# A change to a kernel

A Trainium2 kernel in Tile. Each change is traced through the code before it is run; then its result is given, and at the end why.

## The inputs

From the reference program:

~~~python
kernel_name = 'mk_seq_preln_d4_jaxref_r8_f74b08'
~~~

The reference program's inputs, by name, type and shape:

~~~text
L0_attn_hidden_states: float32 [8, 512, 128]
L0_attn_Wq: float32 [128, 128]
L0_attn_bq: float32 [128]
L0_attn_Wk: float32 [128, 128]
L0_attn_bk: float32 [128]
L0_attn_Wv: float32 [128, 128]
L0_attn_bv: float32 [128]
L0_attn_Wo: float32 [128, 128]
L0_attn_bo: float32 [128]
L0_ffn_w_gate: float32 [352, 128]
L0_ffn_w_up: float32 [352, 128]
L0_ffn_w_down: float32 [128, 352]
L1_attn_Wq: float32 [128, 128]
L1_attn_Aq: float32 [128, 8]
L1_attn_Bq: float32 [8, 128]
L1_attn_Wk: float32 [128, 128]
L1_attn_Ak: float32 [128, 8]
L1_attn_Bk: float32 [8, 128]
L1_attn_Wv: float32 [128, 128]
L1_attn_Av: float32 [128, 8]
L1_attn_Bv: float32 [8, 128]
L1_attn_Wp: float32 [128, 128]
L1_ffn_w1_w: float32 [512, 128]
L1_ffn_w1_s: float32 [512]
L1_ffn_w2_w: float32 [512, 128]
L1_ffn_w2_s: float32 [512]
L1_ffn_h1_w: float32 [512, 512]
L1_ffn_h1_s: float32 [512]
L1_ffn_h2_w: float32 [512, 512]
L1_ffn_h2_s: float32 [512]
L1_ffn_w3_w: float32 [128, 512]
L1_ffn_w3_s: float32 [128]
L2_attn_W_qkv: float32 [384, 128]
L2_ffn_W_r: float32 [128, 128]
L2_ffn_W_k: float32 [128, 128]
L2_ffn_W_v: float32 [128, 128]
L2_ffn_mu_r: float32 [128]
L2_ffn_mu_k: float32 [128]
L3_attn_W_in: float32 [512, 128]
L3_attn_conv_w: float32 [256, 1, 4]
L3_attn_conv_b: float32 [256]
L3_attn_W_x: float32 [32, 256]
L3_attn_B_log: float32 [256, 16]
L3_attn_W_out: float32 [128, 256]
L3_attn_ln_g: float32 [128]
L3_attn_ln_b: float32 [128]
L3_ffn_W_Q: float32 [128, 128]
L3_ffn_W_K: float32 [128, 128]
L3_ffn_W_O: float32 [128, 128]
L3_ffn_W_inv: float32 [128, 128]
L3_ffn_V_fwd: float32 [8, 128, 64]
L3_ffn_W_fwd: float32 [8, 128, 64]
L3_ffn_U_fwd: float32 [8, 128, 64]
L3_ffn_b_fwd: float32 [8, 128]
L3_ffn_V_inv: float32 [8, 128, 64]
L3_ffn_W_inv_exp: float32 [8, 128, 64]
L3_ffn_U_inv: float32 [8, 128, 64]
L3_ffn_b_inv: float32 [8, 128]
L3_ffn_router_w1: float32 [128, 128]
L3_ffn_router_b1: float32 [128]
L3_ffn_router_w2: float32 [8, 128]
L3_ffn_router_b2: float32 [8]
L3_ffn_alpha_bi: float32 []
L3_ffn_expert_bias: float32 [8]
~~~

## The kernel

This version passes the check below. Parts that the changes do not touch are left out, as marked.

~~~python
import math
from contextlib import ExitStack
import concourse.bass as bass
import concourse.tile as tile
from concourse import mybir
from concourse._compat import with_exitstack
from concourse.masks import make_causal_mask, make_identity
F32 = mybir.dt.float32
BF16 = mybir.dt.bfloat16
U32 = mybir.dt.uint32
F32R = mybir.dt.float32r
ENG = mybir.EngineType
ENGINES = {ENG.PE, ENG.Activation, ENG.DVE, ENG.Pool, ENG.SP}
# ... lines 14 to 17 left out
P = 128
B, T, D = 8, 512, 128
NT = T // P
# ... lines 21 to 23 left out
MROW = 31
CROW = 8
R1, R2 = 62, 64
I_FFN = 352
NBLK_I = I_FFN // 16
KCH = ((0, 128), (128, 128), (256, 96))
# ... lines 30 to 37 stand in the diff
    for k in ap.shape[1:]:
        n *= k
    return n
class Engine:
    def __init__(self, plan, key, engine):
        self._plan, self._key, self._engine = plan, key, engine
    def __getattr__(self, op):
        emit = getattr(self._engine, op)
        def call(*args, **kw):
            self._plan.enter(self._key, op, args, kw)
            return emit(*args, **kw)
        return call
class Pieces:
    def __init__(self, plan, tiles):
        self.plan, self.free = plan, list(tiles)
    def ready(self, n):
        if len(self.free) < n:
            return None
        return sorted(self.plan.idle(t) for t in self.free)[n - 1] if n else 0.0
    def take(self):
        t = min(self.free, key=self.plan.idle)
        self.free.remove(t)
        return t
    def give(self, *ts):
        self.free.extend(ts)
class Banks:
    def __init__(self, plan, pairs):
        self.plan, self.pairs = plan, pairs
        self.free = [[True, True] for _ in pairs]
# ... lines 67 to 69 left out
    def options(self):
        out = [(sum(f), self.plan.idle(self._bank(i, h)), i, h) for i, f in enumerate(self.free) for h in range(2) if f[h]]
        return sorted(out)
    def ready(self, n):
        o = self.options()
        return sorted(x[1] for x in o)[n - 1] if len(o) >= n else None
    def pair_ready(self, n):
        o = sorted(self.plan.idle(self.pairs[i]) for i, f in enumerate(self.free) if all(f))
# ... lines 78 to 88 stand in the diff
        return bank
    def take_pair(self):
        i = min((i for i, f in enumerate(self.free) if all(f)), key=lambda i: self.plan.idle(self.pairs[i]))
        self.free[i] = [False, False]
        self.where[id(self.pairs[i])] = (i, None, self.pairs[i])
        return self.pairs[i]
    def give(self, *ts):
        for t in ts:
            i, h, _ = self.where.pop(id(t))
            if h is None:
                self.free[i] = [True, True]
            else:
                self.free[i][h] = True
class Plan:
    TABLES = {AF.Exp: "exp", AF.Tanh: "exp", AF.Gelu: "gelu"}
# ... lines 104 to 113 stand in the diff
            first = (ap.offset % 1024) // 512
            return [(name, h) for h in range(first, 2 if _free(ap) > 512 else first + 1)]
        return [name]
    def idle(self, ap):
# ... lines 118 to 183 stand in the diff
                self.tiles[k] = (w, max(r, end))
# ... lines 185 to 226 stand in the diff
            if what == "pair":
                r = self.pools["bank"].pair_ready(n)
            elif what == "spare":
                r = 0.0 if len(self.pools["slot"].free) >= (n() if callable(n) else n) else None
            else:
                r = self.pools[what].ready(n)
# ... lines 233 to 239 stand in the diff
            first = None
            for s in self.streams:
                t = self.begins(s)
                if t is None:
                    continue
                if s[4] is None:
                    best = s
                    break
                key = s[4][0]
                lag = t - self.t[key]
                first = t if first is None else min(first, t)
            if best is None:
                ready = [(self.begins(s), s[1], i, s) for i, s in enumerate(self.streams)]
                ready = [r for r in ready if r[0] is not None]
                assert ready, [(s[0], s[4] and (s[4][0], s[4][2]), s[3] - self.done) for s in self.streams]
                first = min(r[0] for r in ready)
                best = min((r for r in ready if r[0] <= first + 0.15), key=lambda r: (r[1], r[0], r[2]))[3]
            self.cur = best[0]
            try:
                best[4] = next(best[2])
# ... lines 260 to 267 stand in the diff
    pe, act, dve = Engine(plan, PE, tc.nc.tensor), Engine(plan, ACT, tc.nc.scalar), Engine(plan, DVE, tc.nc.vector)
    pool, sp = Engine(plan, POOL, tc.nc.gpsimd), Engine(plan, SP, tc.nc.sync)
    fixed = ctx.enter_context(tc.tile_pool(name="fixed", bufs=1))
# ... lines 271 to 274 left out
    def const(shape, name, dtype=F32):
        return fixed.tile(shape, dtype, name=name, tag=name)
    slots = plan.pools["slot"] = Pieces(plan, [const([P, T], f"s{i}") for i in range(N_SLOTS)])
    banks = plan.pools["bank"] = Banks(
        plan, [psum.tile([P, 2, 512], F32, tag=f"pair{i}", name=f"pair{i}_") for i in range(4)]
    )
    idle_a = const([P, P], "idle_a", BF16)
    idle_b = const([P, T], "idle_b", BF16)
    opened = []
    def fill(n):
# ... lines 285 to 287 left out
        if o:
            _, _, i, h = max(o, key=lambda x: x[1])
# ... lines 290 to 299 left out
    plan.filler = fill
# ... lines 301 to 308 left out
    x_in = d["x"].rearrange("(b t p) d -> b p t d", b=B, p=P)
    x_out = out.rearrange("(b t p) d -> b p t d", b=B, p=P)
    xs = [const([P, NT, D], f"x{b}") for b in range(B)]
# ... lines 312 to 315 left out
    def load(engine, dst, pack, *fields):
        off = layout[pack][fields[0]][0]
        end = sum(layout[pack][fields[-1]])
        rows = d[pack].shape[0]
        engine.dma_start(out=dst[0:rows, 0 : end - off], in_=d[pack][:, off:end])
# ... lines 321 to 330 left out
    sp.dma_start(out=xs[0], in_=x_in[0])
# ... lines 332 to 334 left out
    rows_t = const([P, n_rows], "rows")
# ... lines 336 to 339 left out
    def moments(src, name, eps=1e-5):
# ... lines 341 to 350 left out
    def normalized(src, nm, engine, spare=0):
        yield need(DVE, src, slot=1, spare=spare)
# ... lines 353 to 360 left out
    def transposed(src, spare=0):
        yield need(PE, src, bank=1, slot=1, spare=spare)
        ps, dst = banks.take(), slots.take()
# ... lines 364 to 368 left out
    def normal_transposed(src, nm, engine, spare=0):
        xn = yield from normalized(src, nm, engine, spare)
# ... lines 371 to 373 left out
    def evacuate(dst, ps, scale=None):
        if plan.t[ACT] <= plan.t[DVE]:
            act.activation(dst, ps, AF.Copy if scale is None else AF.Identity, **({} if scale is None else {"scale": scale}))
        elif scale is None:
# ... lines 378 to 382 left out
    def add_to_x(b, ps):
        dve.tensor_tensor(xs[b], tokens(ps), xs[b], ALU.add)
    qs = [const([P, 4, T], f"q{i}", F32R) for i in range(3)]
    ks = [const([P, 4, T], f"k{i}", F32R) for i in range(3)]
    vas = [const([P, NT, 8, 3, 16], f"va{i}") for i in range(2)]
    spread = {(n, i): dram.tile([P, 4, T], F32R, tag=f"m{n}{i}", name=f"m{n}{i}") for n in "qk" for i in range(2)}
    layers = {}
    place = {e: n for n, e in enumerate(ORDER)}
    rows_in = [None] * 3
    xTs, sums_of = {}, {}
    prepared, arrived, left = set(), set(), set()
    def const_rows(engine, dst, row, src):
        n = src.shape[0]
        for j in range(2):
            at = 64 * j + row
            engine.dma_start(out=raw(dst[at : at + n]), in_=raw(src.unsqueeze(1).to_broadcast([n, 4, T])))
    def strip(va, tj, h):
        return va[:, tj, h // 2, h % 2 : h % 2 + 2, :].rearrange("p c v -> p (c v)")
    def prep(e):
# ... lines 402 to 409 stand in the diff
        for which, scale in (("q", 1.0 / math.sqrt(DH)), ("k", 1.0)):
            yield need(PE, xT, bank=1, slot=3)
            ps, f, hi, lo = banks.take(), slots.take(), slots.take(), slots.take()
            pe.matmul(ps, lhsT=L[f"w{which}"], rhs=xT, start=True, stop=True)
            if L[f"b{which}"] is None:
                act.mul(f, ps, scale)
            else:
                act.activation(f, ps, AF.Identity, bias=L[f"b{which}"], scale=scale)
# ... lines 418 to 421 left out
            yield need(SP, hi, lo)
            m = spread[which, place[e] % 2]
            for i, c in enumerate((hi, lo)):
                dst = m[:, i::2, :] if which == "q" else m[:, 2 * i : 2 * i + 2, :]
# ... lines 426 to 431 stand in the diff
            m, dst = spread[which, i // 2 % 2], bufs[i % 3]
            yield need(SP, m, when=lambda: e in prepared and (i < 3 or i - 3 in left))
            kind = (e // B, hb if e // B == 1 else 0)
            if which == "q" and rows_in[i % 3] != kind:
                rows_in[i % 3] = kind
                layers[e // B]["rows"](i % 3, hb)
            v = raw(m.rearrange("(x j y e) c t -> j (e c) x y t", x=2, j=2, y=4))
            for j in range(2):
                sp.dma_start(out=raw(dst[64 * j : 64 * j + 32]), in_=v[j][:, hb])
        arrived.add(i)
    def project_values(e):
        L, xT, va = layers[e // B], xTs.pop(e), vas[place[e] % 2]
        yield need(PE, xT, bank=1)
        psv = banks.take()
        for t in range(NT):
            pe.matmul(psv[:, t * D : (t + 1) * D], lhsT=xT[:, t * P : (t + 1) * P], rhs=L["wv"], start=True, stop=True)
        act.copy(va[:, :, :, 0:3:2, 0:DH], psv.rearrange("p (t x s e) -> p t x s e", t=NT, s=2, e=DH))
        banks.give(psv)
        slots.give(xT)
        if e >= B:
            return
        yield need(PE, va, bank=1, slot=1)
        psu, vs = banks.take(), slots.take()
        for tj in range(NT):
            for x in range(4):
                c = tj * P + 32 * x
                pe.matmul(
                    psu[32 * x : 32 * x + 32, 0:P], lhsT=w("l0a", "later")[:, c : c + 32],
                    rhs=va[:, tj, x // 2 : 8 : 2, x % 2 : x % 2 + 2, :].rearrange("p g c v -> p g (c v)"),
                    start=tj == 0, stop=tj == NT - 1, skip_group_check=True,
                )
        dve.tensor_tensor(
            vs.rearrange("p (g x c) -> p g x c", g=NG, x=4),
            psu[:, 0:P].rearrange("p (g c) -> p g c", g=NG).unsqueeze(2).to_broadcast([P, NG, 4, 32]),
            w("l0a", "own").rearrange("p (g x) -> p g x", g=NG).unsqueeze(3).to_broadcast([P, NG, 4, 32]), ALU.mult,
        )
        banks.give(psu)
        sums_of[e] = vs
    def shift(i):
        e, hb = ORDER[i // 2], i % 2
        kind = e // B
        causal, tri = kind < 2, kind == 1
        L, nm = layers[kind], f"a{i}"
        q, k = qs[i % 3], ks[i % 3]
        mx = small.tile([P, NT, 2, 4], F32, tag="mx", name=f"mx_{nm}", bufs=3)
        for ti in range(NT):
# ... lines 478 to 484 stand in the diff
                    for j in range(2):
                        rows = slice(64 * j, 64 * j + R1)
                        pe.matmul(
                            sc[:, j, gi, :], lhsT=q[rows, p0 + gi, ti * P : (ti + 1) * P],
                            rhs=k[rows, p0 + gi, 0:n], start=gi == 0, stop=not tri and gi == ng - 1,
                            skip_group_check=tri or ng > 1,
# ... lines 491 to 501 stand in the diff
                banks.give(pair)
        m2 = mx.rearrange("p t j x -> p t (j x)")
        if kind == 0:
# ... lines 505 to 507 left out
        yield need(PE, m2, bank=1, slot=2)
        ps, m0, m1 = banks.take(), slots.take(), slots.take()
# ... lines 510 to 515 left out
        yield need(SP, m1)
        for j in range(2):
            for c in range(2):
                at = 64 * j + R1 + c
                sp.dma_start(out=raw(q[at : at + 1]), in_=(m0, m1)[c][4 * j : 4 * j + 4])
        slots.give(m0, m1)
    contexts = {}
    def values(i):
        e, hb = ORDER[i // 2], i % 2
        kind, b = divmod(e, B)
        block, causal, tri = kind == 0, kind < 2, kind == 1
        L, va = layers[kind], vas[i // 2 % 2]
        q, k = qs[i % 3], ks[i % 3]
        if hb == 0:
            yield need(ACT, slot=1)
            contexts[e] = slots.take()
        vs = sums_of.get(e)
        def add(u, j, lhsT, rhs, i0, first, last):
            r = 32 * (2 * j + u)
            pe.matmul(av[r : r + 32, i0:T], lhsT=lhsT, rhs=rhs, start=first, stop=last, skip_group_check=True)
        def sums(s, tj, et):
            i0 = P * tj if causal else 0
            for u in range(2):
                for j in range(2):
                    add(
                        u, j, strip(va, tj, 8 * hb + 4 * j + 2 * u + s), et[2 * u + j][:, i0:T], i0,
                        s == 0 and tj == 0, not block and s == 1 and tj == NT - 1,
                    )
            slots.give(*et)
            if s == 0 and tj == 0:
                opened.append(av)
        av, last = None, None
        for s in range(2):
            for tj in range(NT):
# ... lines 550 to 556 stand in the diff
                        rows = slice(64 * j, 64 * j + R2)
                        pe.matmul(
                            ps[:, i0:T], lhsT=k[rows, p, tj * P : (tj + 1) * P], rhs=q[rows, p, i0:T],
                            start=True, stop=not tri, skip_group_check=tri,
# ... lines 561 to 570 stand in the diff
                        t = slots.take()
                        act.activation(t[:, i0:T], ps[:, i0:T], AF.Exp)
                        et.append(t)
                    banks.give(*pair)
                if av is None:
# ... lines 576 to 588 stand in the diff
                    pe.matmul(ps, lhsT=L["vkeys"][rows, n, :], rhs=q[rows, n, :], start=n == 0, stop=n == 3)
                act.activation(ev, ps, AF.Exp)
# ... lines 591 to 601 stand in the diff
                    for j in range(2):
                        h = 8 * hb + 4 * j + 2 * u + s
                        strip4 = v4[:, h // 2, 2 * (h % 2) : 2 * (h % 2) + 2, :].rearrange("p c v -> p (c v)")
                        add(u, j, strip4, evs[j], 0, False, s == 1)
            slots.give(*evs)
            if hb:
# ... lines 608 to 614 stand in the diff
        act.copy(cT, av)
        banks.give(av)
        yield need(PE, cT, bank=1)
        ps = banks.take()
# ... lines 619 to 623 left out
        rc = small.tile([P, NT, 8, 1], F32, tag="rc", name=f"rc_a{e}_{hb}", bufs=3)
        dve.reciprocal(rc, pv[:, :, :, DH : DH + 1])
        dve.tensor_tensor(
            cx.rearrange("p (t h e) -> p t h e", t=NT, h=NH)[:, :, 8 * hb : 8 * hb + 8, :], pv[:, :, :, 0:DH],
            rc.to_broadcast([P, NT, 8, DH]), ALU.mult,
        )
        banks.give(ps)
    def whole(e, cx):
        kind, b = divmod(e, B)
        wo = layers[kind]["wo"]
        if wo is None:
            yield need(POOL, cx)
            pool.tensor_tensor(xs[b], tokens(cx), xs[b], ALU.add)
            slots.give(cx)
            return
        cT = yield from transposed(cx)
        slots.give(cx)
        yield need(PE, cT, bank=1)
        ps = banks.take()
        for t in range(NT):
            pe.matmul(ps[:, t * D : (t + 1) * D], lhsT=cT[:, t * P : (t + 1) * P], rhs=wo, start=True, stop=True)
        slots.give(cT)
        yield need(DVE, ps)
        add_to_x(b, ps)
        banks.give(ps)
# ... lines 649 to 656 stand in the diff
            dve.tensor_copy(st[0:16].bitcast(F32R), st[0:16])
            act.dma_start(out=raw(r16[i]), in_=st[0:16])
            slots.give(st)
        stage = slots.take()
        dve.memset(stage[0:2], 1.0)
# ... lines 662 to 673 stand in the diff
    def block_rows(i, h):
        const_rows(sp, qs[i], 32, r16[0])
        const_rows(sp, ks[i], 32, r16[1])
    def causal_rows(i, h):
        const_rows(sp, qs[i], 32, r16[2])
        const_rows(sp, ks[i], 32, r16[3])
        for c in range(2):
            for j in range(2):
                sp.dma_start(
                    out=raw(ks[i][64 * j + 32 + c : 64 * j + 33 + c]),
                    in_=raw(al[c, 8 * j + 4 * h : 8 * j + 4 * h + 4, :]),
                )
    def full_rows(i, h):
        const_rows(sp, qs[i], 32, r16[4])
    def block_tables():
# ... lines 689 to 691 left out
        for n in ("bq", "bk"):
            bc = const([P, 1], f"{n}c")
# ... lines 694 to 696 left out
            biases.append(bc)
        bq = const([P, 1], "bqs")
        dve.tensor_scalar(bq, biases[0], 1.0 / math.sqrt(DH), None, ALU.mult)
        x_bias = const([P, D], "x_bias")
        vkeys = parts(shared, 4)
        layers[0] = dict(
            wq=w("l0a", "WqT"), wk=w("l0a", "WkT"), wv=w("l0a", "WvT"), wo=w("l0a", "WoT"), bq=bq, bk=biases[1],
            x_bias=x_bias, vkeys=vkeys, rows=block_rows, engine=pool,
        )
# ... lines 706 to 712 stand in the diff
        yield need(DVE, bvc, slot=1)
        bvb = slots.take()[:, 0:P]
        dve.tensor_copy(bvb, bvc.to_broadcast([P, P]))
        yield need(PE, bvb, w("l0a", "WoT"), rows_t, bank=1)
        psb = banks.take()
        pe.matmul(psb[:, 0:D], lhsT=bvb, rhs=w("l0a", "WoT"), start=True, stop=True)
        dve.tensor_tensor(layers[0]["x_bias"], psb[:, 0:D], row("bo"), ALU.add)
        banks.give(psb)
    def block_keys():
        yield need(SP, slot=2)
        freed[0] = [wa]
        own, later = const([P, NH + 1], "own"), slots.take()
        freed[0].append(later)
# ... lines 726 to 746 stand in the diff
        load(sp, lw, "l1a", "WqT", "WkT", "WvT", "WpT")
        load(sp, lo, "lora", "Bq", "Aq", "Bk")
        load(sp, lo2, "lora", "Ak", "Bv", "Av")
        merged = {}
        for i, n in enumerate("qkv"):
            yield need(PE, lw, lo, lo2, bank=1)
            ps = banks.take()
            pe.matmul(ps[:, 0:D], lhsT=w("lora", f"B{n}"), rhs=w("lora", f"A{n}"), start=True, stop=True)
# ... lines 755 to 759 left out
        yield need(POOL, slot=2)
        st, st2 = slots.take(), slots.take()
        off = layout["l1a"]
        slope = const([NH, 1], "slope")
        for j in range(2):
            for p in range(8):
                h4, hm = 2 * (p // 4) + j, p % 4
                col = off["slope"][0] + h4
                sp.dma_start(
                    out=slope[8 * j + p : 8 * j + p + 1], in_=d["l1a"][32 * hm + CROW : 32 * hm + CROW + 1, col : col + 1]
# ... lines 770 to 772 left out
        sp.dma_start(out=ramp, in_=d["l1a"][CROW, col : col + T].partition_broadcast(NH))
# ... lines 774 to 778 left out
        sp.dma_start(out=raw(al[0]), in_=high)
        sp.dma_start(out=raw(al[1]), in_=ramp)
        n64 = T // 64
        for i, cuts in enumerate((((128, -64, 1, 0.0), (-65, 64, -1, 0.0)), ((-65, 64, -1, -BIG),))):
            yield need(POOL, st2)
# ... lines 784 to 793 left out
            sp.dma_start(out=raw(r16[2 + i]), in_=late)
        slots.give(st, st2)
        tri = const([P, 3, P], "tri", BF16)
        make_identity(tc.nc, tri[:, 0, :])
        make_causal_mask(tc.nc, tri[:, 1, :], -BIG)
        pool.memset(tri[:, 2, :], 0.0)
        pool.affine_select(
            out=tri[:, 2, :], in_=tri[:, 2, :], compare_op=ALU.is_ge, fill=-BIG, base=0, pattern=[[1, P]],
# ... lines 802 to 814 stand in the diff
        lw, wm = slots.take(), slots.take()
        load(sp, lw, "l2a", "WqkvT")
        pool.memset(wm[0:16], 0.0)
        sp.dma_start(out=raw(r16[4]), in_=wm[0:16])
        yield need(POOL, lw)
        qkv = w("l2a", "WqkvT").rearrange("p (h s e) -> p h s e", h=NH, s=3)
        ws = []
        for i in range(3):
            t = wm[:, i * D : (i + 1) * D]
            pool.tensor_copy(t.rearrange("p (h e) -> p h e", h=NH), qkv[:, :, i, :])
            ws.append(t)
        slots.give(lw)
        layers[2] = dict(
            wq=ws[0], wk=ws[1], wv=ws[2], wo=None, bq=None, bk=None, x_bias=None, rows=full_rows, engine=pool,
# ... lines 829 to 831 left out
    def fp4_begin(src, amax, spare):
        nb = amax.shape[-1]
        n = 16 * nb
        yield need(ACT, src, slot=2, spare=spare)
# ... lines 836 to 842 left out
    def fp4_scales(amax, nm):
# ... lines 844 to 847 left out
        sc, rem, step = per_block("sc"), per_block("rem"), per_block("step")
# ... lines 849 to 867 left out
        yield need(DVE, mag, slot=2, spare=spare)
# ... lines 869 to 884 left out
    def fp4(src, nb, nm, spare=4):
        amax = amax_tile(nm, nb)
        mag, sign = yield from fp4_begin(src, amax, spare)
        sc, rs = yield from fp4_scales(amax, nm)
# ... lines 889 to 891 left out
        yield need(SP, slot=3)
# ... lines 893 to 907 left out
        yield need(SP, slot=1, spare=8)
        nat = slots.take()
        sp.dma_start(out=nat[:, 0:I_FFN], in_=d["l0f"][:, off + 6 * D : off + 6 * D + I_FFN])
        wq = yield from fp4(nat, NBLK_I, "wd")
        yield need(PE, wq, bank=1)
        ps = banks.take()
# ... lines 914 to 919 left out
    def fp4_ffn(b):
# ... lines 921 to 926 left out
        amax, found, done, scales = amax_tile(f"h{nm}", 4 * NBLK_I), {}, {}, []
        def at(ap, c):
# ... lines 929 to 969 left out
        def last():
# ... lines 971 to 993 left out
    tern = {}
    def ternary_weights():
# ... lines 996 to 1005 left out
        sc = const([P, 16], "tscales")
# ... lines 1007 to 1055 left out
        ps = banks.take()
# ... lines 1057 to 1095 left out
        yield need(PE, bl, t, bank=1)
        ps = banks.take()
# ... lines 1098 to 1101 left out
        yield need(PE, bl, bank=1, slot=1)
        ps, mix = banks.take(), slots.take()
# ... lines 1104 to 1112 left out
        yield need(POOL, slot=2, spare=8)
# ... lines 1114 to 1131 left out
        yield need(PE, sm, bank=1, slot=1)
        ps, nat = banks.take(), slots.take()
# ... lines 1134 to 1139 left out
        yield need(SP, slot=1)
# ... lines 1141 to 1172 left out
        yield need(SP, slot=3, spare=7)
# ... lines 1174 to 1181 left out
        sp.dma_start(out=st[0:16, 0:P], in_=d["r16"][:, bo : bo + P])
# ... lines 1183 to 1186 left out
        yield need(PE, st, bank=1)
        ps = banks.take()
# ... lines 1189 to 1191 left out
        yield need(PE, st, bank=1)
        ps = banks.take()
# ... lines 1194 to 1223 left out
        yield need(PE, mixed[0], bank=1, slot=1)
# ... lines 1225 to 1232 left out
        yield need(PE, mixed[1], bank=1, slot=1)
# ... lines 1234 to 1240 left out
        yield need(PE, kr, bank=1)
# ... lines 1242 to 1323 left out
    def experts(b):
        nm = f"m{b}"
        xT = yield from normal_transposed(xs[b], nm, pool, first_of("out", b, 2, 9))
        yield need(DVE, xT, slot=1)
# ... lines 1328 to 1370 left out
        yield need(POOL, ex, slot=1)
# ... lines 1372 to 1376 left out
        yield need(PE, e4, bank=1, rw=1)
        ps, rw = banks.take(), rws.take()
# ... lines 1379 to 1385 left out
        yield need(PE, rw, bank=1)
# ... lines 1387 to 1390 left out
        def up(br, c, pr, last):
            for t in range(NT):
                pe.matmul(
                    acc[:, t * D : (t + 1) * D], lhsT=pr[:, t * P : (t + 1) * P],
                    rhs=late["us"][br][:, c * D : (c + 1) * D], start=False, stop=last, skip_group_check=True,
                )
            slots.give(pr)
        for t in range(NT):
            pe.matmul(
                acc[:, t * D : (t + 1) * D], lhsT=rw[:, t * P : (t + 1) * P], rhs=bb,
                start=t == 0, stop=False, skip_group_check=True,
            )
        opened.append(acc)
        for br in range(2):
            for c in range(4):
                cs = slice(c * P, (c + 1) * P)
# ... lines 1407 to 1412 left out
                ps = banks.take()
                pe.matmul(ps, lhsT=late["vw"]["q", br][:, cs], rhs=xT, start=True, stop=True)
# ... lines 1415 to 1421 stand in the diff
                banks.give(ps)
                if waiting is not None:
# ... lines 1424 to 1427 left out
        rws.give(rw)
        yield need(PE, waiting[2])
        opened[:] = [t for t in opened if t is not acc]
# ... lines 1431 to 1433 left out
        banks.give(acc)
        yield need(SP, xs[b])
# ... lines 1436 to 1443 stand in the diff
    plan.add("fullw", 9, full_tables(), after=["att10"])
    plan.add("latew", 9, late_weights(), after=["fullw", "tern4"])
    plan.add("expertw", 9, expert_weights(), after=["latew", "tern7"])
# ... lines 1447 to 1457 stand in the diff
            after.append(f"prep{ORDER[n - 1]}")
# ... lines 1459 to 1464 stand in the diff
        for i in (2 * n, 2 * n + 1):
            plan.add(f"arr{i}", 0, arrive(i), [f"arr{i - 1}"] if i else ["tables"])
            plan.add(f"shift{i}", 4, shift(i), [f"prep{e}", "keys"] + ([f"shift{i - 1}"] if i else []))
            plan.add(f"values{i}", 3, values(i), [f"shift{i}", f"pv{n}"] + ([f"values{i - 1}"] if i else []))
    for b in range(B):
        plan.add(f"quant{b}", 20 + b, fp4_ffn(b), [f"att{b}", "fp4w"] + ([f"quant{b - 1}"] if b else []))
        plan.add(f"tern{b}", 30 + b, ternary_ffn(b), [f"att{B + b}", "ternw"] + ([f"tern{b - 2}"] if b > 1 else []))
        plan.add(f"mix{b}", 40 + 3 * b, channel_mix(b), [f"att{2 * B + b}", "latew"])
# ... lines 1473 to 1475 left out
def _laid_out(i):
    import numpy as np
    f = np.float32
    def chunks(a):
        return a.reshape(-1, P, a.shape[1]).transpose(1, 0, 2).reshape(P, -1)
    def cols(v):
# ... lines 1482 to 1568 left out
    rows = {
# ... lines 1570 to 1598 left out
~~~

## The check

Each version is built for the chip and then run in the instruction-level simulator with its race detector on. The run must end, and the outputs must be finite and agree with the reference within bounds. A version can fail by a data race, a semaphore race, a deadlock, NaN or inf, wrong values, a read of memory that it has not written, or a refusal by the build. The simulator fills memory that was never written with NaN and refuses most reads of bytes that still belong to an earlier tile. Tile gives a tile its slot at its first write; tiles of one tag take their slots in the order in which the code first writes them, while other ready work may be reordered; a deadlock over slots is found when the kernel is built.

## Change 1, to the kernel above

~~~diff
--- before.py
+++ after.py
@@ -30,8 +30,9 @@
 N_SLOTS = 54
 ROUND_HALVES = 1.5 * 2.0**22
 ORDER = tuple(range(3 * B))
-CYCLE = 1 / 2400
-SPELL, ENOUGH, FILLS = 3.4, 0.6, (512, 256, 128)
+CYCLE, LOAD, DRAIN = 1 / 2400, 0.1, 0.1
+WINDOW, BUSY, ENOUGH = 3.413, 0.375, 0.5
+FILLS, SPARE = (512, 256, 128), 0.5
 PE, ACT, DVE, POOL, SP = "PE", "ACT", "DVE", "POOL", "SP"
 def _free(ap):
     n = 1
@@ -78,11 +79,8 @@
         return o[n - 1] if len(o) >= n else None
     def take(self):
         o = self.options()
-        t0 = min(x[1] for x in o)
-        now = max(self.plan.t[PE], t0) + 0.2
-        for _, t, i, h in o:
-            if t <= now:
-                break
+        early = [x for x in o if x[1] <= self.plan.t[PE] - 0.3]
+        _, _, i, h = early[0] if early else min(o, key=lambda x: x[1])
         self.free[i][h] = False
         bank = self._bank(i, h)
         self.where[id(bank)] = (i, h, bank)
@@ -104,10 +102,11 @@
     def __init__(self):
         self.t = {k: 0.0 for k in (PE, ACT, DVE, POOL, SP)}
         self.dma, self.table = 0.0, None
-        self.tiles = {}
+        self.tiles, self.others = {}, {}
         self.pools = {}
         self.streams, self.done = [], set()
-        self.work, self.load, self.filler = [], 0.0, None
+        self.began, self.tiling, self.group = 0.0, (P, P), [None, 0.0, 0]
+        self.loads, self.work, self.warm, self.filler = {}, [], [], None
     def keys(self, ap):
         name = ap.name
         if name.startswith("pair"):
@@ -118,66 +117,65 @@
         return max(max(self.tiles.get(k, (0.0, 0.0))) for k in self.keys(ap))
     def written(self, ap):
         return max(self.tiles.get(k, (0.0, 0.0))[0] for k in self.keys(ap))
-    def cost(self, key, op, out, ins, kw, args):
+    def cost(self, key, op, out, ins):
         n = _free(out)
-        if key == PE:
-            if op == "transpose":
-                return 0.17
-            dt = kw["lhsT"].dtype
-            if dt == F32R:
-                return 0.043 + 0.25e-3 * n
-            if dt == BF16:
-                return 0.03 + 0.25e-3 * n
-            if out.shape[0] <= 32:
-                return 0.035 + 0.415e-3 * n
-            return 0.02 + 1.67e-3 * n
+        bank = any(a.name.startswith("pair") for a in ins)
         if key == ACT:
-            return 0.19 + 0.82e-3 * n
+            return (0.052 if ins[0].name.startswith("pair") else 0.092) + 0.834e-3 * n, 0.125
         if key == DVE:
             if op == "tensor_reduce":
-                return 0.12 + 1.08e-3 * _free(ins[0])
+                return 0.065 + 1.04e-3 * _free(ins[0]), 0.082
             if op == "bn_stats":
-                return 0.27
+                return 0.2, 0.07
             if op == "bn_aggr":
-                return 0.18
+                return 0.1, 0.09
             if op == "reciprocal":
-                return 0.33
+                return 0.24 + 4e-3 * min(n, 32), 0.03
             if op in ("tensor_scalar", "tensor_copy", "memset"):
-                return 0.2 + (1.03e-3 if ins and ins[0].name.startswith("pair") else 0.62e-3) * n
+                return (0.13 + 1.045e-3 * n if bank else max(0.14, 0.06 + 0.6e-3 * n)), 0.085
             if op == "tensor_tensor_scan":
-                return 0.2 + 2.1e-3 * n
-            return 0.2 + 0.98e-3 * n
+                return 0.07 + 2.1e-3 * n, 0.08
+            return 0.09 + 1.05e-3 * n, 0.085
         if op in ("tensor_copy", "memset"):
-            return 0.1 + 1.0e-3 * n
+            return 0.1 + 1.0e-3 * n, 0.08
         if op == "tensor_scalar":
-            return 0.25 + (4.3e-3 if n == 128 else 1.2e-3) * n
-        return (0.3 if n > 4 else 0.9) + 1.9e-3 * n
+            return (0.78 if n == 128 else 0.31 + 2.3e-3 * n), 0.05
+        if op == "tensor_tensor":
+            return (1.14 if n <= 4 else 0.3 + 1.75e-3 * n), 0.05
+        return 1.0, 0.1
     def enter(self, key, op, args, kw):
         aps = [a for a in args if hasattr(a, "offset")] + [v for k, v in kw.items() if k not in ("out",) and hasattr(v, "offset")]
         out = kw["out"] if "out" in kw else aps.pop(0)
-        start = self.t[key]
+        start = 0.0
         for a in aps:
             start = max(start, self.written(a))
-        if not (key == PE and op == "matmul" and kw.get("start") is not True):
+        dma = op == "dma_start"
+        if key == PE or dma:
+            start = max([start] + [self.others.get((k, dma), 0.0) for k in self.keys(out)])
+        else:
             start = max(start, self.idle(out))
-        if op == "dma_start":
-            self.t[key] = start + 0.45
-            n = 4.0 * _free(out) * out.shape[0]
-            self.dma = max(self.dma, start + 0.5) + n / 245e3
+        if key == PE:
+            end = self.array(op, start, _free(out), kw.get("lhsT"))
+        elif op == "dma_start":
+            start = max(start, self.t[key])
+            self.t[key] = start + 0.5
+            self.dma = max(self.dma, start + 0.5) + 4.0 * _free(out) * out.shape[0] / 245e3
             end = self.dma + 1.6
         else:
-            d = self.cost(key, op, out, aps, kw, args)
-            if key == PE:
-                start = self.keep_busy(start)
-                self.worked(start + d, self.array_time(op, out, kw))
+            start = max(start, self.t[key])
             if key == ACT:
                 func = [v for v in list(args) + list(kw.values()) if isinstance(v, AF) and v in self.TABLES]
                 if func and self.TABLES[func[0]] != self.table:
                     self.table = self.TABLES[func[0]]
-                    d += 1.28
-            end = start + d
-            self.t[key] = end
-            end += 0.12
+                    start += 1.28
+            issue, rest = self.cost(key, op, out, aps)
+            self.t[key] = start + issue
+            end = start + issue + rest + 0.05
+        for a in aps + [out]:
+            for k in self.keys(a):
+                for d in (False, True):
+                    if not (dma if d else key == PE):
+                        self.others[k, d] = max(self.others.get((k, d), 0.0), end)
         for a in aps:
             for k in self.keys(a):
                 w, r = self.tiles.get(k, (0.0, 0.0))
@@ -185,42 +183,70 @@
         for k in self.keys(out):
             w, r = self.tiles.get(k, (0.0, 0.0))
             self.tiles[k] = (max(w, end), r)
-    def array_time(self, op, out, kw):
-        n = _free(out)
-        if op == "transpose":
-            return 2 * n * CYCLE
-        lhsT = kw["lhsT"]
-        passes = 4 if lhsT.dtype == F32 else 1
-        return passes * n * CYCLE * lhsT.shape[0] / P * min(_free(lhsT), P) / P
-    def worked(self, end, a):
-        self.work.append((end, a))
-        self.load += a
-        while self.work[0][0] < end - SPELL:
-            self.load -= self.work.pop(0)[1]
-    def keep_busy(self, start):
-        while self.filler is not None and start - self.t[PE] > FILLS[-1] * CYCLE + 0.03:
-            n = next(n for n in FILLS if n * CYCLE + 0.03 < start - self.t[PE])
-            at = self.t[PE] + n * CYCLE + 0.03
-            while self.work and self.work[0][0] < at - SPELL:
-                self.load -= self.work.pop(0)[1]
-            if self.load >= ENOUGH * SPELL:
-                self.t[PE] = min(start, max(self.t[PE] + 0.05, self.work[0][0] + SPELL - (at - self.t[PE]) + 0.001))
+    def array(self, op, ready, n, lhsT):
+        rows, cols = (P, P) if lhsT is None else (lhsT.shape[0], _free(lhsT))
+        full = lhsT is not None and lhsT.dtype == F32
+        tiling = (P if rows > 64 else 64, P if cols > 64 else 64 if cols > 32 else 32)
+        key = (n, full, tiling)
+        if key == self.group[0] and self.group[2] < P * P // (tiling[0] * tiling[1]):
+            begin = max(self.group[1], ready + LOAD)
+            self.group[2] += 1
+        else:
+            begin = self.earliest(ready, tiling)
+            begin = max(self.t[PE], self.fill_wait(begin, ready, tiling))
+            self.group = [key if tiling != (P, P) else None, begin, 1]
+        slow = self.slow(begin)
+        if lhsT is None:
+            time, work = 0.109, 0.109
+        else:
+            time = n * CYCLE * (4 if full else 1)
+            work = time * min(rows, P) / P * min(cols, P) / P
+            if full:
+                time = max(time, 0.223 if tiling[1] == P else 0.11)
+        self.began, self.tiling = begin, tiling
+        self.t[PE] = max(self.t[PE], begin + time * slow)
+        self.worked(begin, work)
+        return begin + time * slow + 0.165 + 0.05
+    def earliest(self, ready, tiling):
+        slow = self.slow(self.t[PE])
+        free = self.began if tiling == self.tiling else self.t[PE] + DRAIN * slow
+        return max(self.t[PE], max(ready, free) + LOAD * slow)
+    def slow(self, t):
+        k = int(t / WINDOW)
+        while len(self.warm) <= k:
+            self.warm.append(self.loads.get(len(self.warm) - 1, 0.0) >= BUSY * WINDOW)
+        return 1 if self.warm[k] else 2
+    def worked(self, t, work):
+        k = int(t / WINDOW)
+        self.loads[k] = self.loads.get(k, 0.0) + work
+        self.work.append((t, work))
+    def fill_wait(self, begin, ready, tiling):
+        while self.filler is not None and begin - self.t[PE] > SPARE:
+            t = self.t[PE] if self.tiling == (P, P) else self.t[PE] + (DRAIN + LOAD)
+            slow = self.slow(t)
+            while self.work and self.work[0][0] < t - WINDOW:
+                self.work.pop(0)
+            if sum(w for _, w in self.work) >= ENOUGH * WINDOW:
+                self.t[PE] = min(begin, t + 0.1)
                 continue
-            if not self.filler(n):
+            n = next((n for n in FILLS if t + n * CYCLE * slow + SPARE / 2 < begin), None)
+            if n is None or not self.filler(n):
                 break
-            self.t[PE] = at
-            self.worked(at, n * CYCLE)
-        return max(start, self.t[PE])
+            self.began, self.tiling, self.group = t, (P, P), [None, 0.0, 0]
+            self.t[PE] = t + n * CYCLE * slow
+            self.worked(t, n * CYCLE)
+            begin = max(begin, self.earliest(ready, tiling))
+        return begin
     def add(self, name, rank, gen, after=()):
         self.streams.append([name, rank, gen, set(after), None])
     def begins(self, s):
         need = s[4]
         if need is None:
             return 0.0 if s[3] <= self.done else None
-        key, tiles, counts, when = need
+        key, tiles, counts, when, tiling = need
         if when is not None and not when():
             return None
-        t = self.t[key]
+        t = 0.0
         for a in tiles:
             t = max(t, self.written(a))
         for what, n in counts.items():
@@ -233,7 +259,7 @@
             if r is None:
                 return None
             t = max(t, r)
-        return t
+        return self.earliest(t, tiling) if key == PE else max(t, self.t[key])
     def run(self):
         while self.streams:
             best = None
@@ -260,8 +286,8 @@
             except StopIteration:
                 self.streams.remove(best)
                 self.done.add(best[0])
-def need(key, *tiles, when=None, **counts):
-    return key, tiles, counts, when
+def need(key, *tiles, when=None, tiling=(P, P), **counts):
+    return key, tiles, counts, when, tiling
 @with_exitstack
 def tile_transformer(ctx: ExitStack, tc: tile.TileContext, d: dict, out: bass.AP, layout: dict):
     plan = Plan()
@@ -402,8 +428,6 @@
         kind, b = divmod(e, B)
         L, nm = layers[kind], f"a{e}"
         xn = yield from normalized(xs[b], nm, L["engine"] if b else dve)
-        if L["x_bias"] is not None:
-            pool.tensor_tensor(xs[b], xs[b], L["x_bias"].unsqueeze(1).to_broadcast([P, NT, D]), ALU.add)
         xT = yield from transposed(xn)
         slots.give(xn)
         xTs[e] = xT
@@ -426,6 +450,10 @@
                 sp.dma_start(out=raw(dst), in_=c.unsqueeze(1).to_broadcast([P, 2, T]))
             slots.give(hi, lo)
         prepared.add(e)
+    def biased(e):
+        b = e % B
+        yield need(POOL, layers[0]["x_bias"], xs[b])
+        pool.tensor_tensor(xs[b], xs[b], layers[0]["x_bias"].unsqueeze(1).to_broadcast([P, NT, D]), ALU.add)
     def arrive(i):
         e, hb = ORDER[i // 2], i % 2
         for which, bufs in (("q", qs), ("k", ks)):
@@ -478,7 +506,7 @@
             n = P * (ti + 1) if causal else T
             ng = T // n if n <= 256 else 1
             for p0 in range(0, 4, ng):
-                yield need(PE, q, k, pair=1, when=lambda: i in arrived)
+                yield need(PE, q, k, pair=1, when=lambda: i in arrived, tiling=(64, P))
                 pair = banks.take_pair()
                 sc = pair[:, :, 0 : ng * n].rearrange("p j (g n) -> p j g n", g=ng)
                 for gi in range(ng):
@@ -491,11 +519,10 @@
                         )
                 for c in range(2 if tri else 0):
                     for j in range(2):
-                        rows, at = slice(64 * j, 64 * j + 64), slice(64 * c, 64 * c + 64)
-                        o = n - P + 64 * c
+                        rows, o = slice(64 * j, 64 * j + 64), n - P + 64 * c
                         pe.matmul(
-                            sc[at, j, :, o : o + 64], lhsT=L["masks"][rows, 0, :],
-                            rhs=L["masks"][rows, 1, :].unsqueeze(1).to_broadcast([64, ng, 64]),
+                            sc[:, j, :, o : o + 64], lhsT=L["eyes"][rows, c, :],
+                            rhs=L["masks"][rows, 0, :].unsqueeze(1).to_broadcast([64, ng, 64]),
                             start=False, stop=c == 1, skip_group_check=True,
                         )
                 dve.tensor_reduce(mx[:, ti, :, p0 : p0 + ng], sc, AX.X, ALU.max)
@@ -550,7 +577,7 @@
                 i0 = P * tj if causal else 0
                 et = []
                 for u in range(2):
-                    yield need(PE, q, k, bank=2, slot=2)
+                    yield need(PE, q, k, bank=2, slot=2, tiling=(64, P))
                     p = 2 * u + s
                     pair = [banks.take() for j in range(2)]
                     for j, ps in enumerate(pair):
@@ -561,10 +588,9 @@
                         )
                     for c in range(2 if tri else 0):
                         for j, ps in enumerate(pair):
-                            rows, at = slice(64 * j, 64 * j + 64), slice(64 * c, 64 * c + 64)
-                            o = i0 + 64 * c
+                            rows, o = slice(64 * j, 64 * j + 64), i0 + 64 * c
                             pe.matmul(
-                                ps[at, o : o + 64], lhsT=L["masks"][rows, 0, :], rhs=L["masks"][rows, 2, :],
+                                ps[:, o : o + 64], lhsT=L["eyes"][rows, c, :], rhs=L["masks"][rows, 1, :],
                                 start=False, stop=c == 1, skip_group_check=True,
                             )
                     for j, ps in enumerate(pair):
@@ -576,13 +602,13 @@
                     yield need(PE, bank=1)
                     av = banks.take()
                 if last is not None:
-                    yield need(PE, last[2][3], va)
+                    yield need(PE, last[2][3], va, tiling=(P, 32))
                     sums(*last)
                 last = (s, tj, et)
         evs = []
         if block:
             for j in range(2):
-                yield need(PE, q, bank=1, slot=1)
+                yield need(PE, q, bank=1, slot=1, tiling=(64, P))
                 ps, ev = banks.take(), slots.take()
                 rows = slice(64 * j, 64 * j + R2)
                 for n in range(4):
@@ -591,11 +617,11 @@
                 banks.give(ps)
                 evs.append(ev)
         left.add(i)
-        yield need(PE, last[2][3], va)
+        yield need(PE, last[2][3], va, tiling=(P, 32))
         opened[:] = [t for t in opened if t is not av]
         sums(*last)
         if block:
-            yield need(PE, vs, *evs)
+            yield need(PE, vs, *evs, tiling=(P, 32))
             v4 = vs.rearrange("p (x c v) -> p x c v", x=8, c=4)
             for s in range(2):
                 for u in range(2):
@@ -608,7 +634,10 @@
                 slots.give(sums_of.pop(e))
         plan.add(f"half{i}", 1, half(e, hb, av, contexts[e]))
         if hb:
-            plan.add(f"att{e}", 1, whole(e, contexts.pop(e)), after=[f"half{i - 1}", f"half{i}"])
+            plan.add(
+                f"att{e}", 1, whole(e, contexts.pop(e)),
+                after=[f"half{i - 1}", f"half{i}"] + ([f"bias{e}"] if block else []),
+            )
     def half(e, hb, av, cx):
         yield need(ACT, av, slot=1)
         cT = slots.take()
@@ -649,8 +678,10 @@
     r16 = dram.tile([5, 16, T], F32R, tag="r16", name="r16")
     ones_r = dram.tile([2, T], F32R, tag="ones_r", name="ones_r")
     al = dram.tile([2, NH, T], F32R, tag="al", name="al")
-    masks = const([P, 3, 64], "masks", BF16)
+    masks = const([P, 2, 64], "masks", BF16)
+    eyes = const([P, 2, P], "eyes", BF16)
     def first_tables():
+        yield need(ACT)
         for i, n in enumerate(("qconst", "kconst")):
             st = slots.take()
             act.dma_start(out=st[0:16], in_=source("l0a", n)[CROW : CROW + 16])
@@ -662,12 +693,14 @@
         sp.dma_start(out=raw(ones_r), in_=stage[0:2])
         slots.give(stage)
         for i in range(3):
+            yield need(DVE)
             dve.memset(raw(ks[i]), 0.0)
+            yield need(POOL)
             pool.memset(raw(qs[i]), 0.0)
+            yield need(SP, ks[i])
             const_rows(sp, ks[i], R1, ones_r)
-            if i == 0:
-                yield need(DVE)
         for va in vas:
+            yield need(POOL)
             pool.memset(va, 0.0)
             for c in (0, 2):
                 pool.memset(va[:, :, :, c, DH : DH + 1], 1.0)
@@ -706,7 +739,7 @@
     def block_tables_late():
         yield need(SP)
         sp.dma_start(out=xs[1], in_=x_in[1])
-        pool.dma_start(out=rows_t, in_=d["rows"].partition_broadcast(P))
+        sp.dma_start(out=rows_t, in_=d["rows"].partition_broadcast(P))
         bvc = const([P, 1], "bvc")
         at = layout["rows"]["bv"][0]
         act.dma_start(out=bvc, in_=d["rows"][at : at + D].unsqueeze(1))
@@ -726,21 +759,23 @@
         load(sp, later, "l0a", "later")
         load(sp, own[:, 0:NH], "l0a", "own")
         load(sp, own[:, NH : NH + 1], "l0a", "floor")
-        for b in range(2, B):
-            sp.dma_start(out=xs[b], in_=x_in[b])
-        yield need(POOL, slot=1)
+        yield need(POOL, slot=1, when=lambda: "tables" in plan.done)
         vst = slots.take()
         pool.memset(vst, 0.0)
         v4 = parts(vst, 4)
         src = source("l0a", "vkeys").rearrange("(s r) c -> r s c", r=32)
         for j in range(2):
-            pool.dma_start(out=v4[64 * j + 32 : 64 * j + 48], in_=src[CROW : CROW + 16])
+            act.dma_start(out=v4[64 * j + 32 : 64 * j + 48], in_=src[CROW : CROW + 16])
             for c in range(2):
                 r = 64 * j + 62 + c
-                pool.dma_start(out=v4[r : r + 1], in_=src[MROW : MROW + 1])
+                act.dma_start(out=v4[r : r + 1], in_=src[MROW : MROW + 1])
         yield need(DVE, vst)
         dve.tensor_copy(layers[0]["vkeys"], v4)
         slots.give(vst)
+    def load_x():
+        for b in range(2, B):
+            yield need(SP, when=lambda: 2 * b - 3 in arrived)
+            sp.dma_start(out=xs[b], in_=x_in[b])
     def causal_tables():
         yield need(SP, slot=4)
         lw, lo, lo2, wm = slots.take(), slots.take(), slots.take(), slots.take()
@@ -802,13 +837,15 @@
             channel_multiplier=-1,
         )
         yield need(DVE, tri)
-        for i in range(3):
-            for j in range(2):
-                at = slice(64 * j, 64 * j + 64)
-                dve.tensor_copy(masks[at, i, :], tri[at, i, at])
+        dve.memset(eyes, 0.0)
+        for j in range(2):
+            at = slice(64 * j, 64 * j + 64)
+            for i in range(2):
+                dve.tensor_copy(masks[at, i, :], tri[at, 1 + i, at])
+                dve.tensor_copy(eyes[at, i, 64 * i : 64 * i + 64], tri[at, 0, at])
         layers[1] = dict(
             wq=merged["q"], wk=merged["k"], wv=merged["v"], wo=wm[:, 3 * D : 4 * D], bq=None, bk=None, x_bias=None,
-            masks=masks, rows=causal_rows, engine=dve,
+            masks=masks, eyes=eyes, rows=causal_rows, engine=dve,
         )
     def full_tables():
         yield need(SP, slot=2)
@@ -1415,7 +1452,7 @@
                 yield need(DVE, ps, pr)
                 dve.tensor_tensor(pr, ps, pr, ALU.mult)
                 banks.give(ps)
-                yield need(PE, rw, bank=1)
+                yield need(PE, rw, bank=1, tiling=(64, P))
                 ps = banks.take()
                 pe.matmul(ps, lhsT=sels[br][:, cs], rhs=rw, start=True, stop=True)
                 dve.tensor_tensor(pr, ps, pr, ALU.mult)
@@ -1436,8 +1473,9 @@
         sp.dma_start(out=x_out[b], in_=xs[b])
     block_tables()
     plan.add("tables", 0, first_tables())
-    plan.add("bias", 0, block_tables_late())
-    plan.add("keys", 1, block_keys(), after=["bias"])
+    plan.add("bias", 0, block_tables_late(), after=["prep0"])
+    plan.add("x", 1, load_x())
+    plan.add("keys", 1, block_keys(), after=["prep0"])
     plan.add("causal", 8, causal_tables(), after=["half3"])
     plan.add("fp4w", 9, fp4_weights(), after=["shift0"])
     plan.add("ternw", 9, ternary_weights(), after=["att5", "causal"])
@@ -1447,11 +1485,11 @@
     plan.add("blockend", 0, block_end(), after=["att7"])
     plan.add("fp4end", 0, fp4_free(), after=[f"fp4{b}" for b in range(B)])
     plan.add("ternend", 0, ternary_end(), after=[f"tern{b}" for b in range(B)])
-    before = {0: "bias", 1: "fp4", 2: "tern"}
-    tables = {0: "bias", 1: "causal", 2: "fullw"}
+    before = {1: "fp4", 2: "tern"}
+    tables = {0: None, 1: "causal", 2: "fullw"}
     for n, e in enumerate(ORDER):
         kind, b = divmod(e, B)
-        after = [tables[kind]]
+        after = [tables[kind]] if kind else []
         if kind:
             after.append(f"{before[kind]}{b}")
         if n:
@@ -1459,6 +1497,8 @@
         if n > 1:
             after.append(f"arr{2 * n - 3}")
         plan.add(f"prep{e}", 1, prep(e), after)
+        if kind == 0:
+            plan.add(f"bias{e}", 5, biased(e), [f"prep{e}", "bias"])
         plan.add(
             f"pv{n}", 2, project_values(e), [f"prep{e}", "keys"] + ([f"half{2 * n - 3}", f"pv{n - 1}"] if n > 1 else [])
         )
~~~

### Trace

1. The diff, hunk by hunk.
- Constants, `Banks.take`, `Plan.__init__`, `cost`, `enter`, `array`, `earliest`, `slow`, `worked`, `fill_wait`, `begins`, `need`: the host-side time model. It decides emission order, the choice of bank and the filler matmuls.
- `prep`: the `x_bias` add on `xs[b]` leaves. `biased(e)` carries it as stream `bias{e}`, and `att{e}` follows it.
- `shift`, `values`: the mask matmuls use `eyes[rows, c, :]` (64 × 128) and write all 128 partitions. The mask indices go 1→0 and 2→1.
- `masks` shrinks to [P, 2, 64]; `eyes` [P, 2, P] bf16 is new.
- `first_tables`: more yields.
- The `rows_t` load moves from pool to sp.
- `block_keys`: a `when`; the `v4` loads move from pool to act; the loads of `xs[2..7]` move to `load_x`.
- `causal_tables` fills `masks` and `eyes`.
- `experts`: a `tiling` hint.
- Stream order: `bias` and `keys` follow `prep0`; block preps lose `"bias"`; stream `x` is new.

2. Does the model code run in Python? `need` returns five items and `begins` unpacks five. `cost` returns a pair on every branch and `enter` unpacks a pair. In `fill_wait`, the `continue` branch sets `t[PE] = min(begin, t + 0.1)` with `t >= t[PE]`, so the gap shrinks by at least 0.1. The filler branch advances `t[PE]` to `t + n * CYCLE * slow`. `earliest` then gives at most `max(t[PE], ready + LOAD*slow, ...)`, which does not keep a gap above 0.5 open, so the loop ends. In `take`, `early[0]` and `min(o, ...)` both return free halves only. The body of `fill` is left out.

3. Mask product in `shift`, kind 1. For ti=0: n=128, ng=4, o=0 and 64. For ti=1: n=256, ng=2, o=128 and 192. For ti=3: n=512, ng=1, o=384 and 448. `eyes[at, i, 64i:64i+64] = tri[at, 0, at]` puts a 64 × 64 identity in columns 64i.., zeros elsewhere from `dve.memset(eyes, 0.0)`. So `lhsT.T @ rhs` puts the mask on partitions 64c..64c+63 and adds zero to the other 64. `masks[at, 0]` is `tri[at, 1, at]`, the old index 1; `masks[at, 1]` is the old index 2, used in `values`. The score matmul wrote these columns on all 128 partitions (`lhsT` has 128 columns), so the written-bits are set and `start=False` adds. The values match the old form. Row tile j writes bank j of the pair, or `pair[j]`, so two row tiles never share a bank here.

4. Who writes `eyes` before its first read? The memset and copies precede `layers[1] = dict(...)` in `causal_tables`, and kind 1 preps follow `"causal"`. All operands are bf16 SBUF on DVE with one input each. SBUF grows by 512 − 128 = 384 bytes per partition; the total cannot be formed from the printed lines.

5. Moved DMAs. For direct DMAs like these loads, the Trainium skill, "DMA: Bandwidth & Descriptors", ties only casts and accumulation to the GpSimd queue. `rows_t` is F32 by default and `vst` is an F32 slot. The same sources are already loaded by `act.dma_start` (`bvc` from `d["rows"]`, `st` from `source("l0a", n)`) into F32 tiles, so the dtypes agree and there is no cast. A source that repeats is allowed.

6. The bias add. `biased(e)` follows `prep{e}` and `"bias"`. The layer norm reads `xs[b]` in `prep` before the add, as before. `x_bias` is written at the end of `block_tables_late`. `whole` adds to `xs[b]` after `bias{e}`. `layers[0]["x_bias"]` exists from `block_tables()`, called before any stream runs. That order closes it.

7. Is `xs[1]` loaded before `prep1` reads it? The load is in stream `bias`, rank 0, after `prep0`; `prep1` has rank 1 and now follows only `prep0`. When `prep0` ends, both have `s[4] is None` and are primed in list order without emitting. Then `bias` begins at `t[SP]`. `prep1` yields `need(DVE, src, slot=1)` inside `normalized`, and `written(xs[1])` is 0.0 for a tile never written, so it begins at `max(t[DVE], slot)`. `prep0` has just issued at least four SP DMAs at 0.5 each, after waiting for `hi, lo`. So `t[SP]` lies ahead of `t[DVE]`, unless the `ks` memsets of `tables` have pushed DVE on. If the gap exceeds 0.15, `prep1` is emitted first. Also `normalized` may call `moments` before its yield; the printed lines show the yield directly after the `def`, so priming emits nothing. The suspicion stays open.

8. Correction of scale for step 7. The last segment of `prep0` begins at `need(SP, hi, lo)` for "k" and issues two DMAs, so `t[SP]` is at least written(lo) + 1.0. The engine that writes `hi` and `lo` is in the left-out lines 418 to 421. On DVE, each `dve.memset(raw(ks[i]))` of 2048 elements costs about 1.29 in the model. With rank 0 these three run whenever DVE is within 0.15 of the earliest stream, while `prep0` waits for `xs[0]`, so probably early. Whether one remains to lift `t[DVE]` past `t[SP]` depends on the model's clock, which cannot be run by hand. With none left, DVE is the earliest engine by about 1.0 and `prep1` wins over `bias`, reading `xs[1]` before any write is traced. `arr0` also needs SP with rank 0 and comes later in the list, so it only pushes `t[SP]` further.

9. `xs[2..7]`. `load_x` emits `xs[b]` once `2b − 3 in arrived`: b=2 needs 1, b=7 needs 11. `prep{b}` follows `arr{2b−3}` and `prep{b−1}`, but not `x`. At that moment stream `x` (rank 1) begins at `t[SP]`, which `arrive` has just advanced by its DMAs. `prep{b}` (rank 1) begins at `t[DVE]`, with `written` again 0.0. Ties in rank go to the earlier time `r[0]`. So when `t[DVE] < t[SP]` and `prep{b−1}` is already done, `prep{b}` can be traced before the load. For b=2, `arr1` needs only `0 in prepared`, so it may end before `prep1` does, which gives `x` room. For b=3, `arr3` waits on `0 in left`, late, while `prep2` is long finished; `prep3` and the load of `xs[3]` become ready at the same instant. In that phase DVE runs ahead with the reductions of `shift` (about 1.1 each), so either engine can lead. The same contest repeats for b=4 to 7.

10. Is the read closed elsewhere? The lambda's `b` is current at each yield, so `when` is right. No printed line makes `prep{b}` depend on `x` or `bias`. Lines 312 to 315, 332 to 334 and 353 to 360 are left out. Tile orders by traced access, so a read traced before the load reads bytes never written under that name.

11. Remaining places. `"tables" in plan.done` becomes true, since `tables` depends on nothing. `keys` no longer follows `bias`, and it uses only its own tiles; `shift` and `pv` follow `keys`. `arr0` follows `tables`, which zeroes `qs` and `ks`. `own` and `later` loads precede `pv`.

12. Weighing. The arithmetic changes close in steps 3 to 6. The riskiest accesses are the reads of `xs[1]` and `xs[3..7]` in `prep`, whose loads are ordered only by modelled time; the old edges through `"bias"` are gone and no line replaces them. Six separate contests must all go to the load, and the first, in step 8, leans toward `prep1`. The schedule is fixed at build time, so a pass is possible. The forecast is a read of an `xs` tile before its load.

Verdict before the run: it reads memory that it has not written, or goes out of bounds (chance of passing: 36 in 100).

### Result

The version read memory that it had not written, or went out of bounds.

~~~text
RuntimeError: Attempt to read data for sbuf tensor x1_136 (id: 68) accessed memory that's uninitialized
~~~

## Trying a fix

Steps 7 and 8 found it: `x1_136` is `xs[1]`, read by `prep1` before stream `bias` traced its load. The repair makes every `prep` wait for a traced write of its `xs[b]`, which also closes the contests of step 9 for `xs[2]` to `xs[7]`.

~~~diff
--- before.py
+++ after.py
@@ -428,4 +428,5 @@
         kind, b = divmod(e, B)
         L, nm = layers[kind], f"a{e}"
+        yield need(DVE, xs[b], when=lambda: plan.written(xs[b]) > 0.0)
         xn = yield from normalized(xs[b], nm, L["engine"] if b else dve)
         xT = yield from transposed(xn)
~~~

`enter` records a positive end time for each load, so `plan.written(xs[b])` turns positive only once the load is traced. No cycle arises: the load of `xs[1]` follows `prep0`, and the load of `xs[b]` needs `arr{2b-3}`, which `prep{b}` needs already. The patch takes no slot, bank or SBUF. The changed emission order may still expose a second fault behind the first, in the mask products or left-out lines; a pass is likelier than not. Chance of passing: 77 in 100.

The patched version passed the check.

The pass confirms that holding `prep` until a write of its `xs[b]` is traced is enough. The guard only holds `prep` back in the traced order and gives up no part of the change: a cure. No run tested `xs[2]` to `xs[7]` without it, so that part of the repair is not proven alone, and the patched version was not run on a chip.

## Why change 1 failed

The rule comes from the code: `Plan.run` fixes the traced order, and a stream is held back outright only by `after`, by `when` or by a pool count of its `need` that is not free. `written` gives 0.0 for a tile never written, so it holds nothing back. Before the change, `tables = {0: "bias", ...}` put every block `prep` behind stream `bias`, which loads `xs[1]`.

A chip would be harmed too: the layer norm of batch 1 would be taken from stale SBUF bytes, since the read precedes the load in the traced order (not run).

The trace in hindsight. Steps 7 and 8 decided it; the result bears out that `prep1` beats `bias`.

False in step 8: "`t[SP]` is at least written(lo) + 1.0". A `need` does not move `t[SP]`, and `hi` goes first, so the bound is the larger of written(hi) + 1.0 and written(lo) + 0.5. The three `ks` memsets do not run whenever DVE is near the earliest stream either: `need(POOL)` and `need(SP, ks[i])` stand between them.

False in step 9: "`arr1` needs only `0 in prepared`". It also follows `arr0`. The reductions are not all "about 1.1 each": at `ti` = 2 one covers 768 elements and costs about 0.86 in the model.

False in step 11: `keys` "uses only its own tiles". It writes `layers[0]["vkeys"]`, set in `block_tables`.

False in step 12 for `xs[3..7]`: their old order did not run through `"bias"`. Their loads stood in `block_keys`, and `prep3` follows `arr3`, which waits for `0 in left`, set by `values0` behind `shift0` and `keys`. The move to `load_x` lost that order.

Step 8 rested on left-out lines and a guess at the clock, step 9 on such a guess too.

To carry over. When a change removes an `after` edge or moves a load to another stream in a kernel whose traced order comes from a time model, list each tile that the stream at the removed edge wrote and each tile whose load moved. For each, find what still puts the write before the first read, such as the code order of one stream, a chain of `after` edges, a `when` or a `plan.add` that comes behind the write. Rank and modelled time do not force that order.
